# A change to a kernel

A Trainium2 kernel in raw Bass. Each change is traced through the code before it is run; then its result is given, and at the end why.

## The inputs

From the reference program:

~~~python
kernel_name = 'mk_gps_d4_gnn_r32_3acf6d'
~~~

The reference program's inputs, by name, type and shape:

~~~text
x: float32 [3125, 256]
src: int32 [50000]
dst: int32 [50000]
edge_weight: float32 [50000]
node_vec: float32 [3125]
L0_gnn_weight: float32 [256, 256]
L0_gnn_bias: float32 [256]
L0_mix_Wq: float32 [256, 256]
L0_mix_bq: float32 [256]
L0_mix_Wk: float32 [256, 256]
L0_mix_bk: float32 [256]
L0_mix_Wv: float32 [256, 256]
L0_mix_bv: float32 [256]
L0_mix_Wo: float32 [256, 256]
L0_mix_bo: float32 [256]
L0_mix_W1: float32 [256, 1024]
L0_mix_b1: float32 [1024]
L0_mix_W2: float32 [1024, 256]
L0_mix_b2: float32 [256]
L0_mix_ln1_g: float32 [256]
L0_mix_ln1_b: float32 [256]
L0_mix_ln2_g: float32 [256]
L0_mix_ln2_b: float32 [256]
L0_ffn_Wr: float32 [256, 8]
L0_ffn_br: float32 [8]
L0_ffn_W1: float32 [8, 256, 256]
L0_ffn_b1: float32 [8, 256]
L0_ffn_g1: float32 [8, 256]
L0_ffn_be1: float32 [8, 256]
L0_ffn_m1: float32 [8, 256]
L0_ffn_v1: float32 [8, 256]
L0_ffn_W2: float32 [8, 256, 256]
L0_ffn_b2: float32 [8, 256]
L0_ffn_g2: float32 [8, 256]
L0_ffn_be2: float32 [8, 256]
L0_ffn_m2: float32 [8, 256]
L0_ffn_v2: float32 [8, 256]
L0_ffn_Wo: float32 [8, 256, 256]
L0_ffn_bo: float32 [8, 256]
L1_gnn_W1: float32 [512, 256]
L1_gnn_a_src1: float32 [1, 4, 128]
L1_gnn_a_dst1: float32 [1, 4, 128]
L1_gnn_b1: float32 [512]
L1_gnn_W2: float32 [256, 512]
L1_gnn_a_src2: float32 [1, 1, 256]
L1_gnn_a_dst2: float32 [1, 1, 256]
L1_gnn_b2: float32 [256]
L1_mix_kln_weight: float32 [8, 1, 32]
L1_mix_kln_bias: float32 [8, 1, 32]
L1_mix_vln_weight: float32 [8, 1, 32]
L1_mix_vln_bias: float32 [8, 1, 32]
L1_ffn_Wr: float32 [256, 8]
L1_ffn_W1s: float32 [256, 1024]
L1_ffn_b1s: float32 [1024]
L1_ffn_W2s: float32 [1024, 256]
L1_ffn_b2s: float32 [256]
L1_ffn_W1p: float32 [8, 256, 1024]
L1_ffn_b1p: float32 [8, 1024]
L1_ffn_W2p: float32 [8, 1024, 256]
L1_ffn_b2p: float32 [8, 256]
L2_gnn_W1: float32 [256, 256]
L2_gnn_a_src1: float32 [4, 64]
L2_gnn_a_dst1: float32 [4, 64]
L2_gnn_b1: float32 [256]
L2_gnn_W2: float32 [256, 256]
L2_gnn_a_src2: float32 [1, 256]
L2_gnn_a_dst2: float32 [1, 256]
L2_gnn_b2: float32 [256]
L2_mix_t: float32 [4]
L2_mix_w_qkv: float32 [256, 384]
L2_mix_mem_kv: float32 [2, 4, 32, 4]
L2_mix_w_out: float32 [128, 256]
L2_mix_b_out: float32 [256]
L2_mix_g_out: float32 [256]
L2_mix_g_pre: float32 [256]
L2_ffn_attention_mask: float32 [8, 1, 1, 128]
L2_ffn_wr: float32 [256, 1]
L2_ffn_br: float32 [1]
L2_ffn_w1: float32 [256, 1024]
L2_ffn_b1: float32 [1024]
L2_ffn_w2: float32 [1024, 256]
L2_ffn_b2: float32 [256]
L3_gnn_gat_w: float32 [256, 256]
L3_gnn_gat_a_src: float32 [4, 64]
L3_gnn_gat_a_tgt: float32 [4, 64]
L3_gnn_gat_b: float32 [256]
L3_gnn_ln_local_g: float32 [256]
L3_gnn_ln_local_b: float32 [256]
L3_gnn_ln_global_g: float32 [256]
L3_gnn_ln_global_b: float32 [256]
L3_gnn_ln2_g: float32 [256]
L3_gnn_ln2_b: float32 [256]
L3_gnn_in_proj_w: float32 [512, 256]
L3_gnn_conv_w: float32 [256, 4]
L3_gnn_conv_b: float32 [256]
L3_gnn_x_proj_w: float32 [48, 256]
L3_gnn_dt_proj_w: float32 [256, 16]
L3_gnn_dt_proj_b: float32 [256]
L3_gnn_A_log: float32 [256, 16]
L3_gnn_D_param: float32 [256]
L3_gnn_out_proj_w: float32 [256, 256]
L3_gnn_wl: float32 [256, 256]
L3_gnn_wg: float32 [256, 256]
L3_gnn_ff1_w: float32 [512, 256]
L3_gnn_ff1_b: float32 [512]
L3_gnn_ff2_w: float32 [256, 512]
L3_gnn_ff2_b: float32 [256]
L3_mix_Wq: float32 [256, 256]
L3_mix_Wk: float32 [256, 256]
L3_mix_Wv: float32 [256, 256]
L3_mix_Wm: float32 [256, 256]
L3_mix_W1: float32 [512, 512]
L3_mix_W2: float32 [512, 256]
L3_mix_g1: float32 [256]
L3_mix_b1: float32 [256]
L3_mix_g2: float32 [256]
L3_mix_b2: float32 [256]
L3_ffn_gate_w: float32 [256, 8]
L3_ffn_gate_b: float32 [8]
L3_ffn_w1: float32 [8, 256, 1024]
L3_ffn_b1: float32 [8, 1024]
L3_ffn_w2: float32 [8, 1024, 256]
L3_ffn_b2: float32 [8, 256]
~~~

## The kernel

This version passes the check below. Parts that the changes do not touch are left out, as marked.

~~~python
from contextlib import ExitStack
import concourse.bass as bass
from concourse import mybir
from concourse.alu_op_type import AluOpType as ALU
F32 = mybir.dt.float32
BF16 = mybir.dt.bfloat16
I32 = mybir.dt.int32
ACT = mybir.ActivationFunctionType
AX = mybir.AxisListType
ts = bass.ts
N = 3125
E = 50000
D = 256
KD = D // 128
P = 125
# ... lines 16 to 18 left out
NCH = 7
NC = NCH * CW
FE = -(-E // 128)
F = -(-FE // 4) * 4
FB = 28
# ... lines 24 to 47 left out
    def sb(self, name, shape, dt=F32):
        return self.mem.enter_context(self.nc.sbuf_tensor(f"{name}_{self.n}", shape, dt))
    def sem(self, name):
        s = self.nc.alloc_semaphore(f"{name}_{self.n}")
        self.sems.append(s)
        return s
# ... lines 54 to 61 left out
    def __init__(self, eng, sem, base=0):
        self.eng, self.sem, self.base, self.n = eng, sem, base, 0
# ... lines 64 to 71 left out
def norm_cols(nc, G, src, dst, gain=None, shift=None, add=None, unbounded=False):
# ... lines 73 to 185 left out
def rms_cols(nc, G, src, dst, gain, add=None):
    with Stage(nc) as s:
# ... lines 188 to 190 left out
        sq_done, sq_sums, sum_done, root_done, steps, out_done = [
            s.sem(x) for x in ("sq", "sq_sums", "sum", "root", "steps", "out")]
        PS = G.PS
        with nc.Block() as block:
            @block.gpsimd
            def _(pool):
                for i in range(NCH):
                    if i >= 2:
                        pool.wait_ge(sum_done, i - 1)
                    pool.wait_ge(sq_done, i + 1)
                    pool.tensor_tensor(sqs[i % 2][:, :], sq[i % 2][:, 0, :], sq[i % 2][:, 1, :], ALU.add).then_inc(sq_sums, 1)
            @block.tensor
            def _(pe):
                for i in range(NCH):
                    pe.wait_ge(sq_sums, i + 1)
                    if i >= 2:
                        pe.wait_ge(root_done, i - 1)
                    pe.matmul(PS[:, i % 2, 0:CW], G.ones[:, :], sqs[i % 2][:, :], start=True, stop=True).then_inc(sum_done, 1)
# ... lines 209 to 223 left out
            def _(v):
                c = Chain(v, steps)
                for i in range(NCH):
# ... lines 227 to 230 left out
                    to = dst if add is None else tmp
# ... lines 232 to 240 left out
def dense_cols(nc, G, src, kc, w, mo, out, bias=None, func=ACT.Identity, add=None, kp=128, mp=128):
    NB = min(mo, 4)
    with Stage(nc) as s:
        W = s.sb("W", [kp, kc, mo * mp])
        B = bias if bias is not None else s.sb("B", [mp, mo])
        loaded, mm_done, out_done, zeroed = [s.sem(x) for x in ("loaded", "mm", "out", "zeroed")]
        with nc.Block() as block:
            @block.sync
            def _(sp):
                sp.dma_start(W[:, :, :], w.rearrange("(k p) m -> p k m", p=kp)).then_inc(loaded, 16)
# ... lines 251 to 271 left out
                def _(v):
                    evacuate(v, lambda i, m: v.scalar_tensor_tensor(
                        out=out[:, m, ts(i, CW)], in0=G.PS[0:mp, m % NB, 0:CW], scalar=B[:, m:m + 1],
                        in1=add[:, m, ts(i, CW)], op0=ALU.add, op1=ALU.add))
            else:
                @block.scalar
                def _(act):
                    evacuate(act, lambda i, m: act.activation(
                        out[:, m, ts(i, CW)], G.PS[0:mp, m % NB, 0:CW], func, bias=B[:, m:m + 1]))
def project_rows(nc, G, src, kc, parts, M, dst, bias=(), kp=128, mul=None, store=None):
    with Stage(nc) as s:
        W = s.sb("W", [kp, kc, M])
        B = s.sb("B", [P, M]) if bias else None
        loaded, mm_done, out_done, stored = [s.sem(x) for x in ("loaded", "mm", "out", "stored")]
        n_loads = 16 * (len(parts) + len(bias))
        with nc.Block() as block:
# ... lines 288 to 311 left out
            def _(v):
                v.sem_inc(out_done, U)
                v.wait_ge(loaded, n_loads)
                for i in range(T // U):
                    for u in range(U):
                        t = i * U + u
                        v.wait_ge(mm_done, U + t + 1)
                        to = dst[:, ts(t, 1), :].rearrange("p a m -> p (a m)")
# ... lines 320 to 326 left out
def rows_to_cols(nc, G, rows, M, dst, add=False):
    mo = M // 128
    with Stage(nc) as s:
        turned, out_done = [s.sem(x) for x in ("turned", "out")]
        with nc.Block() as block:
            @block.tensor
            def _(pe):
                pe.sem_inc(turned, U)
                for i in range(T // U):
                    for u in range(U):
                        pe.wait_ge(out_done, i * U + u + 1)
                        for m in range(mo):
                            mm = pe.transpose(G.PS[:, u, m * P:(m + 1) * P], rows[:, i * U + u, ts(m, 128)], G.ident[0:P, 0:P])
                        mm.then_inc(turned, 1)
            @block.vector
            def _(v):
# ... lines 343 to 345 left out
                for i in range(T // U):
                    for u in range(U):
                        t = i * U + u
                        v.wait_ge(turned, U + t + 1)
                        ps = G.PS[:, u, 0:mo * P].rearrange("p (m n) -> p m n", m=mo)
# ... lines 351 to 355 left out
def elu_to_cols(nc, G, rows, M, dst):
    mo = M // 128
    with Stage(nc) as s:
        low, up = [[s.sb(f"{x}{j}", [128, mo, P]) for j in range(4)] for x in ("low", "up")]
        turned, low_done, up_done, exp_done, out_done = [s.sem(x) for x in ("turned", "low", "up", "exp", "out")]
        PS = G.PS
        with nc.Block() as block:
# ... lines 363 to 372 left out
            def _(act):
                for t in range(T):
                    ps = PS[:, t % 6, 0:mo * P].rearrange("p (m n) -> p m n", m=mo)
# ... lines 376 to 398 left out
def spread_gate(nc, G, gates, n, dram):
    W = T * n
    turns = [(a, min(120, W - a)) for a in range(0, W, 120)]
    with Stage(nc) as s:
        R = s.sb("R", [128, len(turns), P])
        turned, copied, stored = [s.sem(x) for x in ("turned", "copied", "stored")]
        flat = gates.rearrange("p t e -> p (t e)")
        with nc.Block() as block:
            @block.tensor
            def _(pe):
                for j, (a, w) in enumerate(turns):
                    pe.transpose(G.PS[0:w, j, 0:P], flat[:, a:a + w], G.ident[0:P, 0:P]).then_inc(turned, 1)
            @block.vector
            def _(v):
                for j, (a, w) in enumerate(turns):
                    v.wait_ge(turned, j + 1)
                    v.tensor_copy(R[0:w, j, :], G.PS[0:w, j, 0:P]).then_inc(copied, 1)
            @block.sync
            def _(sp):
                sp.wait_ge(copied, len(turns))
                done = 0
# ... lines 420 to 439 left out
def ffn(nc, G, src, kc, w1, b1, w2, b2, F, func, out, base=None, chunks=range(NCH), weights=None, load=True, beside=Idle(), late=False):
    MH = F // 128
    with Stage(nc) as s:
# ... lines 443 to 445 left out
        Y = s.sb("Y", [128, KD, CW])
        up_done, h_done, down_done, y_done, out_done = [s.sem(x) for x in ("up", "h", "down", "y", "out")]
        with nc.Block() as block:
            @block.sync
            def _(sp):
                for k in range(kc if load else 0):
                    sp.dma_start(W1[:, k, :], w1[ts(k, 128), :]).then_inc(wt.up_here, 16)
                beside.sync(sp)
            @block.gpsimd
            def _(pool):
                beside.gpsimd(pool)
# ... lines 457 to 501 left out
            def _(v):
# ... lines 503 to 505 left out
                for i, c in enumerate(chunks):
                    if not late:
                        v.wait_ge(down_done, 4 + (i + 1) * MH)
                        for o in range(KD):
                            to = Y[:, o, :] if base is not False else out[:, o, ts(c, CW)]
# ... lines 511 to 560 left out
        stored, turned, out_done = [s.sem(x) for x in ("stored", "turned", "out")]
# ... lines 562 to 568 left out
            def _(sp):
                store(sp, 0)
                sp.wait_ge(stored, 16 * (T // U))
            @block.scalar
            def _(act):
                store(act, 1)
                act.wait_ge(stored, 16 * (T // U))
            @block.tensor
            def _(pe):
                for t in range(T):
                    if t >= 6:
                        pe.wait_ge(out_done, t - 5)
                    for m in range(KD):
                        mm = pe.transpose(G.PS[0:P, t % 6, ts(m, 128)], by_row[:, m, :, t], G.ident[:, :])
                    mm.then_inc(turned, 1)
            @block.vector
            def _(v):
                for t in range(T):
                    v.wait_ge(turned, t + 1)
                    v.tensor_copy(rows[:, t, :], G.PS[0:P, t % 6, 0:D]).then_inc(out_done, 1)
def cols_to_rows(nc, G, src, rows, kb=KD):
    with Stage(nc) as s:
        turned, out_done = [s.sem(x) for x in ("turned", "out")]
# ... lines 592 to 613 left out
        steps, ready, exp_done = [s.sem(x) for x in ("steps", "ready", "exp")]
# ... lines 615 to 626 left out
            def _(act):
                act.wait_ge(ready, 1)
                act.activation(L[:, :, :], L[:, :, :], ACT.Exp).then_inc(exp_done, 1)
def route(nc, G, L, n, top, S, put, take, gate, tile_expert):
    with Stage(nc) as s:
# ... lines 632 to 634 left out
        base, tiles, ends = s.sb("base", [P, n]), s.sb("tiles", [P, n]), s.sb("ends", [P, n])
        spare_i, kept = s.sb("spare_i", [P, T], I32), s.sb("kept", [P, T])
        NT = tile_expert.shape[1] if tile_expert is not None else n
        tile_no, tile_i, owner = s.sb("tile_no", [1, NT]), s.sb("tile_i", [1, NT], I32), s.sb("owner", [1, NT])
        steps, ready, mm_done, made = [s.sem(x) for x in ("steps", "ready", "mm", "made")]
# ... lines 640 to 642 left out
            def _(pool):
                pool.iota(spare_i[:, :], pattern=[[P, T]], base=NT * S, channel_multiplier=1).then_inc(made, 1)
                pool.iota(tile_i[:, :], pattern=[[1, NT]], base=0, channel_multiplier=0).then_inc(made, 1)
# ... lines 646 to 713 left out
            def _(pe):
                pe.wait_ge(ready, 1)
                flat = sel[:, :, :].rearrange("p t e -> p (t e)")
                pe.matmul(G.PS[0:P, 0, 0:T * n], G.upto[:, :], flat, start=True, stop=True).then_inc(mm_done, 1)
                pe.matmul(G.PS[0:P, 1, 0:T * n], G.ones[0:P, 0:P], flat, start=True, stop=True).then_inc(mm_done, 1)
class Spread(Idle):
    def __init__(self, G, s, put, top, far):
        self.G, self.put, self.top, self.far = G, put, top, far
# ... lines 722 to 724 left out
        G = self.G
# ... lines 726 to 744 left out
        self.G, self.take, self.gate, self.top, self.n_rows = G, take, gate, top, n_rows
        self.Y = [s.sb(f"expert_rows{a}", [P, T, D]) for a in range(top)]
        self.moved, self.steps = [s.sem(f"collect_moved{i}") for i in range(T // U)], s.sem("collect_steps")
# ... lines 748 to 770 left out
            def _(pe):
                r.tensor(pe)
            @block.vector
            def _(v):
                r.vector_first(v)
            @block.gpsimd
            def _(pool):
                r.gpsimd(pool)
def experts_ffn(nc, G, w1, b1, w2, b2, F, func, n, S, NT, tile_expert):
    MH, RB = F // 128, S // 128
    with Stage(nc) as s:
# ... lines 782 to 784 left out
        H, Y = s.sb("H", [128, MH, S]), [s.sb(f"Y{j}", [128, RB, D]) for j in range(2)]
# ... lines 786 to 885 left out
            def _(pool):
                r.gpsimd(pool)
            @block.vector
            def _(v):
                r.vector_first(v)
                for i in range(T // U):
                    r.add_up(v, i)
        rows_to_cols(nc, G, r.Y[0], D, G.xT, add=True)
def routed_ffn(nc, G, I, wr, br, experts, n, top, func, S, shared=None):
# ... lines 895 to 919 left out
def bn_ffn(nc, G, I, out, n_exp=8):
    names = ["W1", "W2", "Wo"]
    w = [I["L0_ffn_" + x] for x in names]
    with Stage(nc) as s:
# ... lines 924 to 930 left out
        Y = s.sb("Y", [128, KD, CW])
        steps, ready, root = [s.sem(x) for x in ("steps", "ready", "root")]
        loaded, gate_here = [[s.sem(f"{x}{j}") for j in range(2)] for x in ("loaded", "gate_here")]
        up_done, h_done, y_mm, y_done, out_done, exp_done, cur_done = [
            s.sem(x) for x in ("up", "h", "ymm", "y", "out", "expert", "cur")]
        V = lambda x: G.small("L0_ffn_" + x)
        with nc.Block() as block:
# ... lines 938 to 947 left out
            def _(pool):
                for r in range(n_exp // 2):
                    for j in range(2):
# ... lines 951 to 954 left out
                        pool.dma_start(g_sb[j][:, :], bass.AP(row.tensor, row.offset, [[0, 128], [1, NC]])).then_inc(gate_here[j], 16)
# ... lines 956 to 1030 left out
class Ranking(Idle):
    def __init__(self, G, s, key, dst):
        self.G, self.key, self.dst = G, key, dst
        self.row, self.junk = s.sb("row", [P, N]), s.sb("junk", [P, N])
        self.part, self.turned_key = s.sb("part", [P, 4, T]), s.sb("turned_key", [T, P])
        self.turned, self.copied, self.stored, self.loaded, self.cleared, self.done = [s.sem("rank_" + x) for x in (
# ... lines 1037 to 1069 left out
        G = self.G
# ... lines 1071 to 1079 left out
        turned, copied, spread, steps = [s.sem(x) for x in ("turned", "copied", "spread", "steps")]
        with nc.Block() as block:
            @block.tensor
            def _(pe):
                pe.transpose(G.PS[0:T, 0, 0:P], gate, G.ident[0:P, 0:P]).then_inc(turned, 1)
                pe.wait_ge(copied, 1)
                for t in range(T):
                    pe.matmul(G.PS[:, 1 + t // 4, ts(t % 4, P)], G.ident[0:T, t:t + 1].to_broadcast([T, 128]), row[:, :],
                              start=True, stop=True).then_inc(spread, 1)
# ... lines 1089 to 1101 left out
        steps = s.sem("steps")
        with nc.Block() as block:
            @block.vector
            def _(v):
                fn(Chain(v, steps), v)
def top_k_ffn(nc, G, I):
    kept = N // 2 - 1
    with Stage(nc) as s:
        L, R = s.sb("L", [P, T, 1]), s.sb("R", [P, T])
        flat = L[:, :, :].rearrange("p t a -> p (t a)")
        neg = s.sb("neg", [P, T])
        norm_cols(nc, G, G.xT, G.xn)
        project_rows(nc, G, G.xn, KD, [(I["L2_ffn_wr"], 0)], 1, L, [(I["L2_ffn_br"], 0)])
        vec_steps(nc, lambda c, v: c(v.tensor_scalar(neg[:, :], flat, -1.0, None, ALU.mult)))
        Y = s.sb("Y", [128, KD, NC])
        p = lambda a: I["L2_ffn_" + a]
        with Stage(nc) as s2:
            ffn(nc, G, G.xn, KD, p("w1"), G.small("L2_ffn_b1"), p("w2"), G.small("L2_ffn_b2"), 1024, ACT.Gelu_apprx_tanh, Y,
                beside=Ranking(G, s2, neg, R), late=True)
        def steps(c, v):
            c(v.tensor_scalar(R[:, :], R[:, :], float(kept), None, ALU.is_lt))
# ... lines 1123 to 1149 stand in the diff
        S = s.sb("S", [128, kb])
        zeroed, all_done, steps = [s.sem(x) for x in ("zeroed", "all", "steps")]
        with nc.Block() as block:
            @block.gpsimd
            def _(pool):
                pool.memset(Z[:, :], 0.0).then_inc(zeroed, 1)
            @block.tensor
# ... lines 1157 to 1188 left out
def attend_cols(nc, G, q, kv, ksum, out, kb=KD, add=None):
    with Stage(nc) as s:
        den = s.sb("den", [128, kb, NC]) if ksum is not None else None
        mm_done, ln_done, den_done, out_done = [s.sem(x) for x in ("mm", "ln", "den", "out")]
        first = NCH if ksum is not None else 0
        PS = G.PS
        with nc.Block() as block:
# ... lines 1196 to 1207 left out
            if ksum is not None:
                @block.scalar
                def _(act):
# ... lines 1211 to 1214 left out
                    for i in range(NCH):
                        act.wait_ge(ln_done, i + 1)
                        act.activation(den[:, :, ts(i, CW)], den[:, :, ts(i, CW)], ACT.Exp, scale=-1.0).then_inc(den_done, 1)
# ... lines 1218 to 1230 left out
flat3 = lambda a: a[:, :, :].rearrange("p a b -> p (a b)")
def copy_cols(nc, dst, src):
    vec_steps(nc, lambda c, v: c(v.tensor_copy(dst, src)))
def add_cols(nc, dst, src):
    vec_steps(nc, lambda c, v: c(v.tensor_tensor(dst, dst, src, ALU.add)))
def key_value_sums(nc, G, wk, wv, bk, bv, kv, ksum):
    V0, RS = D, 4
    with Stage(nc) as s:
        W = s.sb("W", [128, KD, 2 * D])
        B = s.sb("B", [P, 2 * D]) if bk is not None else None
        R = [s.sb(f"R{j}", [P, D + 2 * 129]) for j in range(RS)]
        low = [s.sb(f"low{j}", [P, D]) for j in range(RS)]
        S = s.sb("S", [128, KD])
        loaded, made, mm_done, moved, low_done, exp_done, key_done, summed, steps = [
            s.sem(x) for x in ("loaded", "made", "mm", "moved", "low", "exp", "key", "summed", "steps")]
# ... lines 1246 to 1248 left out
        with nc.Block() as block:
            @block.sync
            def _(sp):
                sp.dma_start(W[:, :, 0:D], wk.rearrange("(k p) m -> p k m", p=128)).then_inc(loaded, 16)
                sp.dma_start(W[:, :, D:2 * D], wv.rearrange("(k p) m -> p k m", p=128)).then_inc(loaded, 16)
                if bk is not None:
                    sp.dma_start(B[:, 0:D], over(bk, P)).then_inc(loaded, 16)
                    sp.dma_start(B[:, D:2 * D], over(bv, P)).then_inc(loaded, 16)
            @block.gpsimd
            def _(pool):
                for r in R:
                    pool.memset(r[:, V0:], 1.0).then_inc(made, 1)
# ... lines 1261 to 1280 left out
            def _(act):
                for t in range(T):
                    act.wait_ge(low_done, t + 1)
                    act.activation(low[t % RS][:, :], low[t % RS][:, :], ACT.Exp).then_inc(exp_done, 1)
            @block.vector
            def _(v):
                def evacuate(t):
                    r, ps = R[t % RS], PS[0:P, 2 + t % RS, :]
# ... lines 1289 to 1292 left out
                    if B is not None:
                        v.tensor_tensor(r[:, 0:D], ps[:, 0:D], B[:, 0:D], ALU.add).then_inc(steps, 1)
                        v.tensor_tensor(values(r), ps[:, D:2 * D].rearrange("p (b c) -> p b c", b=KD),
                                        B[:, D:2 * D].rearrange("p (b c) -> p b c", b=KD), ALU.add).then_inc(moved, 1)
                    else:
                        v.tensor_copy(r[:, 0:D], ps[:, 0:D]).then_inc(steps, 1)
                        v.tensor_copy(values(r), ps[:, D:2 * D].rearrange("p (b c) -> p b c", b=KD)).then_inc(moved, 1)
                    v.wait_ge(steps, t + 1)
                    v.tensor_scalar(low[t % RS][:, :], r[:, 0:D], 0.0, None, ALU.min).then_inc(low_done, 1)
# ... lines 1302 to 1322 left out
    dense_cols(nc, G, G.xn, KD, wq, KD, q, bias=bq)
# ... lines 1324 to 1334 left out
        norm_cols(nc, G, b, b, gain=G.vec("L0_mix_ln1_g"), shift=G.vec("L0_mix_ln1_b"))
        ffn(nc, G, b, KD, p("W1"), G.small("L0_mix_b1"), p("W2"), G.small("L0_mix_b2"), 1024, ACT.Relu, a, base=b, beside=beside)
        norm_cols(nc, G, a, G.xT, gain=G.vec("L0_mix_ln2_g"), shift=G.vec("L0_mix_ln2_b"), add=G.xT)
# ... lines 1338 to 1353 left out
                def _(sp):
                    for j, name in enumerate(("kln_weight", "kln_bias", "vln_weight", "vln_bias")):
                        sp.dma_start(wb[:, j, :], over(p(name), P)).then_inc(loaded, 16)
# ... lines 1357 to 1374 left out
                def _(act):
                    act.wait_ge(ready, 1)
                    act.activation(st[:, :], st[:, :], ACT.Sqrt, scale=1.0 / 31).then_inc(root, 1)
            outer_sums(nc, G, R, sq, kv, scale=1.0 / N)
        attend_cols(nc, G, G.xn, kv, None, o, add=G.xn)
        add_cols(nc, flat3(G.xT), flat3(o))
def mix2(nc, G, I):
    p = lambda n: I["L2_mix_" + n]
    HID = 128
    with Stage(nc) as s:
# ... lines 1385 to 1388 left out
        with Stage(nc) as s2:
            R = s2.sb("R", [P, T, 3 * HID])
# ... lines 1391 to 1403 left out
                def _(sp):
                    for j in range(2):
                        sp.dma_start(mem[:, j, :], p("mem_kv")[j].rearrange("h d n -> n (h d)")).then_inc(loaded, 16)
# ... lines 1407 to 1432 left out
                def _(pe):
                    pe.wait_ge(ready, 1)
                    pe.transpose(G.PS[:, 0, 0:P], top[:, :], G.ident[0:P, 0:P]).then_inc(turned, 1)
                    pe.wait_ge(ready, 2)
                    pe.matmul(G.PS[:, 1, 0:HID], G.ones[:, :], tr[:, :], start=True, stop=True).then_inc(turned, 1)
                @block.scalar
                def _(act):
                    act.wait_ge(ready, 3)
                    act.activation(R[:, :, 0:HID], R[:, :, 0:HID], ACT.Exp).then_inc(exp_done, 1)
                    act.activation(K, K, ACT.Exp).then_inc(exp_done, 1)
                    act.activation(mem[:, 0, :], mem[:, 0, :], ACT.Exp).then_inc(exp_done, 1)
# ... lines 1444 to 1452 left out
        attend_cols(nc, G, q, ctxm, None, q, kb=1)
# ... lines 1454 to 1465 left out
        norm_cols(nc, G, msg, msg, gain=G.vec("L3_mix_g1"), shift=G.vec("L3_mix_b1"))
        copy_cols(nc, cat[:, 0:2, :], G.xn[:, :, :])
        ffn(nc, G, cat, 4, p("W1"), G.zero, p("W2"), G.zero, 512, ACT.Relu, q, base=False)
        norm_cols(nc, G, q, G.xT, gain=G.vec("L3_mix_g2"), shift=G.vec("L3_mix_b2"), add=G.xT)
# ... lines 1470 to 1474 left out
        self.G = G
# ... lines 1476 to 1489 left out
        for i, (wt, _, W, H, a_src, a_dst) in enumerate(self.layers):
# ... lines 1491 to 1499 left out
        for i, (_, kc, W, H, _, _) in enumerate(self.layers):
# ... lines 1501 to 1507 left out
        for i, (_, kc, _, H, _, _) in enumerate(self.layers):
# ... lines 1509 to 1511 left out
        for i, (_, kc, _, H, _, _) in enumerate(self.layers):
# ... lines 1513 to 1517 left out
        self.G, self.now = G, FE - later
# ... lines 1519 to 1534 left out
def sort_edges(nc, G, I, scatter):
    MAGIC = 12582912.0
    NBATCH, NQ, GB = F // FB, F // 4, FB // 4
    with Stage(nc) as s:
# ... lines 1539 to 1549 left out
        ranks, base, place = [s.sb(x, [128, F]) for x in ("ranks", "base", "place")]
        place_i, tile_i = scatter.place, s.sb("tile_i", [128, FB], I32)
# ... lines 1552 to 1559 left out
        made, loaded, filled, turned, steps, hot, tallied, deg, summed = [s.sem(x) for x in (
            "made", "loaded", "filled", "turned", "steps", "hot", "tallied", "deg", "summed")]
# ... lines 1562 to 1681 left out
            def _(act):
                scores.load(act)
                for q in range(NQ):
                    act.wait_ge(hotT_mm, q + 1)
                    if q >= 2:
                        act.wait_ge(looked, q - 1)
                    act.activation(ohT[q % 2][:, :, :].rearrange("p f e -> p (f e)"), PS[0:P, 6 + q % 2, :], ACT.Copy).then_inc(hotT_out, 1)
# ... lines 1689 to 1818 left out
        steps, ready, turned, stored, moved = [s.sem(x) for x in ("steps", "ready", "turned", "stored", "moved")]
# ... lines 1820 to 1892 left out
            def _(sp):
                sp.dma_start(G.first_rows.rearrange("(t p) a -> p t a", p=P), G.first_at[:, :].unsqueeze(2)).then_inc(stored, 16)
                sp.wait_ge(ready, 3)
                sp.dma_start(G.slo_row.rearrange("(c t q) -> t c q", c=CT, t=TT), sloT[:, :, :]).then_inc(stored, 16)
                sp.wait_ge(ready, 4)
                sp.dma_start(G.hi_mask[:, :], mask[:, :, :].rearrange("p j b -> p (j b)")).then_inc(stored, 16)
                sp.wait_ge(stored, 48)
            @block.gpsimd
            def _(pool):
                pool.wait_ge(stored, 48)
                pool.wait_ge(ready, 5)
                for g in range(CT):
                    pool.indirect_dma_start(G.tile_first[:, g:g + 1], None, G.first_rows[:, :],
                                            bass.IndirectOffsetOnAxis(ap=first_i[:, g:g + 1], axis=0)).then_inc(moved, 16)
                pool.wait_ge(moved, 16 * CT)
def edge_weights(nc, G, AL, H, TW, loops, everywhere, sums, spare=None):
# ... lines 1909 to 1911 left out
    with Stage(nc) as s:
# ... lines 1913 to 1920 left out
        Z, B = [s.sb(x, [TT, CT, H, 128]) for x in ("Z", "B")]
# ... lines 1922 to 1926 left out
        far, apart = s.sb("far", [P, 512], BF16) if H > 1 else None, s.sem("apart")
        hot_odd = s.sem("hot_odd")
        split, hot, gathered, taken, summed, steps, dmoved, dgot, dload, zturned, tail, ready, rows_done, exp_done, back, out = [
            s.sem(x) for x in ("split", "hot", "gathered", "taken", "summed", "steps", "dmoved", "dgot", "dload", "zturned", "tail",
                               "ready", "rows", "exp", "back", "out")]
# ... lines 1932 to 2137 left out
class EdgeSums:
    def __init__(self, G, s, table, W, H, TW, acc, slots, room=None, bank=0, banks=None, split=None):
        self.G, self.table, self.W, self.H, self.TW, self.acc, self.slots = G, table, W, H, TW, acc, slots
# ... lines 2141 to 2153 left out
        self.summed, self.put, self.hot_done, self.tails, self.low, self.high = [s.sem("edge_" + x) for x in (
            "summed", "put", "hot", "tails", "low", "high")]
# ... lines 2156 to 2191 left out
        _, blocks_of = nc.values_load_multi_w_load_instructions(
            self.G.bucket[0:1, ts(b, TB)], engines=[mybir.EngineType.DVE], min_val=0, max_val=T - 1,
            skip_runtime_bounds_check_because="a count of at most T - 1 comparisons that hold")
        return blocks_of
    def add(self, v, g, b):
# ... lines 2197 to 2200 left out
        to = self.acc[:, ts(b, 1), 0:self.WH].rearrange("p a w -> p (a w)")
        if self.wide:
            to = to.rearrange("p (a w) -> p a w", a=2)
# ... lines 2204 to 2223 left out
def aggregate(nc, G, sums, early=0, own=None, ranking=None):
    NB = ET // TB
    with Stage(nc) as s:
        own_here = s.sem("own")
        with nc.Block() as block:
            @block.sync
            def _(sp):
                if ranking:
                    ranking.sync(sp)
                if own is not None:
                    sp.dma_start(own[:, :, :], sums.table.rearrange("(t p) d -> p t d", p=P)).then_inc(own_here, 16)
                    sp.wait_ge(own_here, 16)
            @block.gpsimd
            def _(pool):
                for g in range(early, ET):
                    sums.gather(pool, g)
            @block.scalar
            def _(act):
                for g in range(ET):
                    sums.scalar(act, g)
            @block.vector
            def _(v):
# ... lines 2246 to 2249 left out
                to = sums.targets(nc, 0)
                sums.scale(v, 0)
                for b in range(NB):
# ... lines 2253 to 2259 left out
                    to = to_next
# ... lines 2261 to 2265 left out
            def _(pe):
                if ranking:
                    ranking.tensor(pe)
                for g in range(ET):
                    sums.tensor(pe, g)
def table_rows(nc, G, src, kc, w, W, table, wa=None, H=0, AL=None, mul=None, acc=None, park=()):
    pair = W + 2 * H > 512
    NB = 4 if pair else 6
    with Stage(nc) as s:
        Wt = s.sb("Wt", [128, kc, W + 2 * H])
        B = [s.sb(f"B{j}", [P, U, W]) for j in range(2)]
        loaded, mm_done, out_done, scores = [s.sem(x) for x in ("loaded", "mm", "out", "scores")]
# ... lines 2278 to 2285 left out
        with nc.Block() as block:
# ... lines 2287 to 2297 left out
            def _(act):
                store(act, 1)
            if acc is not None:
                @block.gpsimd
                def _(pool):
                    pool.memset(acc[:, :, :], 0.0)
# ... lines 2304 to 2321 left out
            def _(v):
                for t in range(T):
                    b, i = t % NB, t // U
                    to = B[i % 2][:, t % U, :]
# ... lines 2326 to 2328 left out
                    if H:
                        ps = G.PS[0:P, 2 * b + 1, 0:2 * H] if pair else G.PS[0:P, b, W:W + 2 * H]
                        v.tensor_copy(AL[:, t, :], ps).then_inc(scores, 1)
                    ps = G.PS[0:P, 2 * b if pair else b, 0:W]
                    if mul is not None:
                        v.tensor_scalar(to, ps, mul[:, t:t + 1], None, ALU.mult).then_inc(out_done, 1)
                    else:
                        v.tensor_copy(to, ps).then_inc(out_done, 1)
def gat(nc, G, layer, src, kc, w, W, H, bias, acc, slots, loops=False, eps=0.0, everywhere=False, room=None, spare=None):
    C, HT = W // H, H * (1 + loops)
    table = G.table[0:N * W].rearrange("(n w) -> n w", w=W)
    with Stage(nc) as s:
        AL, TW = s.sb("AL", [P, T, 2 * H]), s.sb("TW", [128, ET, HT])
        table_rows(nc, G, src, kc, w, W, table, G.wa[layer], H, AL, acc=acc)
# ... lines 2343 to 2349 left out
        steps, ready, exp_done, loaded = [s.sem(x) for x in ("steps", "ready", "exp", "loaded")]
        with nc.Block() as block:
            @block.sync
            def _(sp):
                sp.dma_start(Bw[:, :], over(bias, P)).then_inc(loaded, 16)
            @block.scalar
            def _(act):
                if loops:
                    act.wait_ge(ready, 1)
                    act.activation(M[:, :, :], M[:, :, :], ACT.Exp).then_inc(exp_done, 1)
                    act.activation(ws[:, :, :], ws[:, :, :], ACT.Exp).then_inc(exp_done, 1)
# ... lines 2361 to 2405 left out
        steps, root = s.sem("steps"), s.sem("root")
# ... lines 2407 to 2410 left out
            def _(v):
                v.tensor_tensor(key[:, :], G.out_deg[:, :], G.noise[:, :], ALU.add).then_inc(steps, 1)
                v.tensor_scalar(dg[:, 0, :], G.out_deg[:, :], 1.0, None, ALU.max).then_inc(steps, 1)
                v.tensor_scalar(dg[:, 1, :], G.in_deg[:, :], 1.0, None, ALU.max).then_inc(steps, 1)
                v.wait_ge(root, 1)
                v.reciprocal(dg[:, :, :], dg[:, :, :]).then_inc(steps, 1)
            @block.scalar
            def _(act):
                act.wait_ge(steps, 3)
                act.activation(dg[:, :, :], dg[:, :, :], ACT.Sqrt).then_inc(root, 1)
        table_rows(nc, G, G.xn, KD, I["L0_gnn_weight"], D, table, mul=dg[:, 0, :], acc=acc)
        aggregate(nc, G, sums, ranking=ranking)
# ... lines 2423 to 2425 left out
            def _(sp):
                sp.dma_start(Bw[:, :], over(I["L0_gnn_bias"], P)).then_inc(loaded, 16)
            @block.vector
            def _(v):
                v.tensor_copy(G.place[:, :], place[:, :])
                c = Chain(v, last)
                c(v.tensor_tensor(acc[:, :, :], acc[:, :, :], dg[:, 1, :].unsqueeze(2).to_broadcast([P, T, D]), ALU.mult))
                v.wait_ge(loaded, 16)
                c(v.tensor_tensor(acc[:, :, :], acc[:, :, :], Bw[:, :].unsqueeze(1).to_broadcast([P, T, D]), ALU.add))
        rows_to_cols(nc, G, acc, D, G.xT, add=True)
def far_to_cols(nc, G, far, M, dst):
    mo = M // 128
    with Stage(nc) as s:
        X = s.sb("X", [P, T, M])
        turned, out_done = s.sem("turned"), s.sem("out")
        got = [s.sem(f"got{i}") for i in range(T // U)]
        to = dst[:, :, 0:N].rearrange("p m (q t) -> p m q t", t=T)
        def fetch(eng, half):
            for i in range(half, T // U, 2):
                eng.dma_start(X[:, i * U:(i + 1) * U, :],
                              far.rearrange("(p t) d -> p t d", t=T)[:, i * U:(i + 1) * U, :]).then_inc(got[i], 16)
        with nc.Block() as block:
            @block.sync
            def _(sp):
                fetch(sp, 0)
            @block.scalar
            def _(act):
                fetch(act, 1)
# ... lines 2454 to 2464 left out
            def _(v):
                v.memset(dst[:, :, N:NC], 0.0)
                for t in range(T):
                    v.wait_ge(turned, t + 1)
                    v.tensor_copy(to[:, :, :, t],
                                  G.PS[:, t % U, 0:mo * P].rearrange("p (m n) -> p m n", m=mo)).then_inc(out_done, 1)
def gnn1(nc, G, I):
    p = lambda n: I["L1_gnn_" + n]
    with Stage(nc) as s:
        acc = s.sb("acc", [P, T, 516])
        gat(nc, G, 0, G.xn, KD, p("W1_T"), 512, 4, p("b1"), acc, 24, eps=1e-16)
        h = s.sb("h", [128, 4, NC])
        elu_to_cols(nc, G, acc[:, :, 0:512], 512, h)
        acc2 = acc[:, :, 0:D + 1]
        gat(nc, G, 1, h, 4, p("W2_T"), D, 1, p("b2"), acc2, 48, eps=1e-16, room=flat3(h), spare=acc[:, :, 260:388])
        rows_to_cols(nc, G, acc2[:, :, 0:D], D, G.xT, add=True)
def gnn2(nc, G, I):
    p = lambda n: I["L2_gnn_" + n]
    with Stage(nc) as s:
        room = s.sb("room", [128, 24 * (D + 8)])
        h = room[:, 0:KD * NC].rearrange("p (a b) -> p a b", a=KD)
        with Stage(nc) as s2:
            acc = s2.sb("acc", [P, T, D + 8])
            gat(nc, G, 2, G.xn, KD, p("W1"), D, 4, p("b1"), acc, 24, loops=True, room=room)
            elu_to_cols(nc, G, acc[:, :, 0:D], D, h)
# ... lines 2490 to 2496 stand in the diff
        turned, out_done = s.sem("turned"), s.sem("out")
        with nc.Block() as block:
            @block.gpsimd
            def _(pool):
                for t in range(T):
                    pool.indirect_dma_start(rows[:, t, :], None, far[:, :],
                                            bass.IndirectOffsetOnAxis(ap=index[:, t:t + 1], axis=0)).then_inc(got[t // U], 16)
            @block.tensor
            def _(pe):
                for t in range(T):
                    if t % U == 0:
                        pe.wait_ge(got[t // U], 16 * U)
                    if t >= 6:
                        pe.wait_ge(out_done, t - 5)
                    for m in range(KD):
                        mm = pe.transpose(G.PS[:, t % 6, m * P:(m + 1) * P], rows[:, t, ts(m, 128)], G.ident[0:P, 0:P])
                    mm.then_inc(turned, 1)
            @block.vector
            def _(v):
# ... lines 2516 to 2530 stand in the diff
        with nc.Block() as block:
            @block.scalar
            def _(act):
                act.activation(x, x, func).then_inc(done, 1)
def conv(nc, G, src, w, b, out):
    taps = 4
    with Stage(nc) as s:
        Wc = s.sb("Wc", [128, KD, taps])
        loaded, steps = s.sem("loaded"), s.sem("steps")
        with nc.Block() as block:
            @block.sync
            def _(sp):
                sp.dma_start(Wc[:, :, :], w.rearrange("(k p) j -> p k j", p=128)).then_inc(loaded, 16)
# ... lines 2544 to 2554 left out
def softplus_cols(nc, G, x):
    with Stage(nc) as s:
        y, l, d = [[s.sb(f"{n}{j}", [128, KD, CW]) for j in range(2)] for n in ("y", "l", "d")]
        exp_done, ln_done, steps, out_done, mags = [s.sem(n) for n in ("exp", "ln", "steps", "out", "mags")]
        with nc.Block() as block:
            @block.scalar
            def _(act):
                def fill(i):
# ... lines 2563 to 2566 left out
                    act.activation(y[i % 2][:, :, :], d[i % 2][:, :, :], ACT.Exp, scale=-1.0).then_inc(exp_done, 1)
# ... lines 2568 to 2592 left out
def step_projections(nc, G, xc, w, dt_w, dt_b, X, dt):
    R = 16
# ... lines 2595 to 2600 left out
            def _(pool):
                pool.memset(W[:, :, :], 0.0).then_inc(zeroed, 1)
                pool.memset(V[:, :], 0.0).then_inc(zeroed, 1)
            @block.sync
            def _(sp):
                sp.wait_ge(zeroed, 2)
                for j in range(3):
                    sp.dma_start(W[:, :, 32 * j:32 * j + R], w[:, j * R:(j + 1) * R].rearrange("(k p) m -> p k m", p=128)).then_inc(loaded, 16)
                sp.dma_start(V[0:R, :], dt_w).then_inc(loaded, 16)
# ... lines 2610 to 2629 left out
            def _(v):
                for i in range(NCH):
                    v.wait_ge(x_mm, i + 1)
                    v.tensor_copy(X[:, ts(i, CW)], PS[:, i % 2, 0:CW]).then_inc(x_done, 1)
            @block.scalar
            def _(act):
                for i in range(NCH):
                    for m in range(KD):
                        act.wait_ge(dt_mm, 2 * i + m + 1)
                        act.activation(dt[:, m, ts(i, CW)], PS[:, 2 + 2 * (i % 2) + m, 0:CW], ACT.Identity, bias=dt_b[:, m:m + 1]).then_inc(dt_done, 1)
def state_scan(nc, G, xc, dt, X, z, A_log, Dp, S, y, acc, make_sums):
    UN = S * KD
    with Stage(nc) as s:
# ... lines 2643 to 2647 left out
        loaded, a_done, cleared, dA_done, u_done, dB_done, h_done, last_done, hc_done, spread, summed, y_steps, out_done = [
            s.sem(x) for x in ("loaded", "a", "cleared", "dA", "u", "dB", "h", "last", "hc", "spread", "summed",
                               "y", "out")]
        PS = G.PS
        sums, acc_clear, NB = make_sums(s), s.sem("acc_clear"), ET // TB
        with nc.Block() as block:
            @block.gpsimd
            def _(pool):
                pool.memset(acc[:, :, :], 0.0).then_inc(acc_clear, 1)
                for g in range(ET):
                    sums.gather(pool, g)
            @block.sync
            def _(sp):
                sp.dma_start(A[:, :, :], A_log.rearrange("(k p) s -> p k s", p=128)).then_inc(loaded, 16)
            @block.scalar
            def _(act):
                act.wait_ge(loaded, 16)
                act.activation(A[:, :, :], A[:, :, :], ACT.Exp).then_inc(a_done, 1)
# ... lines 2666 to 2669 left out
                for m in range(NCH * S):
                    i, t = divmod(m, S)
                    for k in range(KD):
# ... lines 2673 to 2677 left out
                        act.activation(dA[n % 4][:, :], dt[:, k, ts(i, CW)], ACT.Exp, scale=A[:, k, t:t + 1]).then_inc(dA_done, 1)
# ... lines 2679 to 2707 left out
            def _(v):
# ... lines 2709 to 2741 left out
                to = sums.targets(nc, 0)
                sums.scale(v, 0)
                for m in range(NCH * S):
# ... lines 2745 to 2771 left out
                    to = to_next
# ... lines 2773 to 2777 left out
        steps, loaded = s.sem("steps"), s.sem("loaded")
        with nc.Block() as block:
            @block.sync
            def _(sp):
                sp.dma_start(Bw[:, :], over(bias, P)).then_inc(loaded, 16)
# ... lines 2783 to 2792 left out
def gnn3(nc, G, I):
    p = lambda n: I["L3_gnn_" + n]
    S, R = 16, 16
    far = G.far[0:N * D].rearrange("(n w) -> n w", w=D)
# ... lines 2797 to 2801 left out
    with Stage(nc) as s:
        place_i = G.place
# ... lines 2804 to 2809 left out
        with Stage(nc) as s2:
# ... lines 2811 to 2826 left out
            state_scan(nc, G, xc, dt, X, z, p("A_log"), G.vec("L3_gnn_D_param"), S, xc, acc, beside)
# ... lines 2828 to 2830 left out
            with nc.Block() as block:
                @block.sync
                def _(sp):
                    sp.dma_start(G.kept[2], flat3(local)).then_inc(restored, 16)
                    sp.dma_start(flat3(G.xn), G.kept[1]).then_inc(restored, 16)
                    sp.dma_start(flat3(G.xT), G.kept[0]).then_inc(restored, 16)
            dense_cols(nc, G, xc, KD, p("out_proj_w_T"), KD, z)
            finish(nc, G, z, far)
            with Stage(nc) as s3:
                s3.sem("all_back")
                with nc.Block() as block:
# ... lines 2842 to 2859 stand in the diff
        act_cols(nc, g[:, :, :], ACT.Sigmoid)
        def blend(c, v):
            c(v.tensor_tensor(flat3(hl), flat3(hl), flat3(ha), ALU.subtract))
            c(v.tensor_tensor(flat3(hl), flat3(hl), flat3(g), ALU.mult))
            c(v.tensor_tensor(flat3(hl), flat3(hl), flat3(ha), ALU.add))
        vec_steps(nc, blend)
        ffn(nc, G, hl, KD, p("ff1_w_T"), G.small("L3_gnn_ff1_b"), p("ff2_w_T"), G.small("L3_gnn_ff2_b"), 512, ACT.Relu, g, base=hl)
        norm_cols(nc, G, g, G.xT, gain=G.vec("L3_gnn_ln2_g"), shift=G.vec("L3_gnn_ln2_b"), add=G.xT)
GNN = {2: gnn1, 4: gnn2, 6: gnn3}
MIX = {2: mix1, 4: mix2, 6: mix3}
def build(nc, I, out):
    class G:
        pass
    with ExitStack() as mem:
        mem.enter_context(nc.allow_non_contiguous_dma(reason="biases, a feature to a partition"))
        sb = lambda name, shape, dt=F32: mem.enter_context(nc.sbuf_tensor(name, shape, dt))
        G.xx = sb("xx", [128, 2 * KD, NC])
        G.xT, G.xn = G.xx[:, 0:KD, :], G.xx[:, KD:2 * KD, :]
        G.ident, G.ones, G.mean = sb("ident", [128, 128]), sb("ones", [128, 128]), sb("mean", [128, 128])
        G.blockmask, G.before, G.upto = sb("blockmask", [128, 128]), sb("before", [P, P]), sb("upto", [P, P])
# ... lines 2880 to 2885 left out
        dram = lambda name, shape, dt=F32: nc.dram_tensor(name, shape, dt, kind="Internal").ap()
# ... lines 2887 to 2893 left out
        G.vectors, G.vec = vectors, lambda name: vectors[:, VECTORS.index(name), :]
# ... lines 2895 to 2898 left out
        G.table = dram("table", (N * 512,))
        G.wa = [dram(f"wa{i}", (kc * 128, 2 * h)) for i, (kc, h) in enumerate(((2, 4), (4, 1), (2, 4), (2, 1), (2, 4)))]
        G.slo_row, G.hi_mask = dram("slo_row", (ET * 128,), BF16), dram("hi_mask", (128, ET * T), BF16)
        G.dst_row = dram("dst_row", (-(-E // 512) * 512,))
        G.first_rows = dram("first_rows", (N, 1), I32)
        G.fills = {h: dram(f"fill{h}", ((ET + T) * 128, h)) for h in (1, 4)}
        G.first_at, G.tile_first = sb("first_at", [P, T], I32), sb("tile_first", [TT, CT], I32)
        G.keep, G.edge_of = sb("keep", [TT, CT, 128], BF16), sb("edge_of", [TT, CT, 129], BF16)
        G.in_first, G.in_last = sb("in_first", [TT, CT, 128], BF16), sb("in_last", [TT, CT, 128], BF16)
# ... lines 2908 to 2914 stand in the diff
            if k == 0:
                with Stage(nc) as s:
                    scatter = Scatter(G, s, 126)
                    sort_edges(nc, G, I, scatter)
                    norm_cols(nc, G, G.xT, G.xn)
                    mix0(nc, G, I, scatter)
                edge_views(nc, G)
                gnn0(nc, G, I)
            elif k in MIX:
                norm_cols(nc, G, G.xT, G.xn)
                GNN[k](nc, G, I)
                MIX[k](nc, G, I)
            if k == 1:
                with Stage(nc) as s:
                    L = s.sb("L", [P, T, 8])
                    norm_cols(nc, G, G.xT, G.xn)
# ... lines 2931 to 2960 left out
~~~

## The check

Each version is built for the chip and then run in the instruction-level simulator with its race detector on. The run must end, and the outputs must be finite and agree with the reference within bounds. A version can fail by a data race, a semaphore race, a deadlock, NaN or inf, wrong values, a read of memory that it has not written, or a refusal by the build. The simulator fills memory that was never written with NaN and refuses most reads of bytes that still belong to an earlier tile.

## Change 1, to the kernel above

~~~diff
--- before.py
+++ after.py
@@ -1123,27 +1123,39 @@
             c(v.tensor_tensor(flat, flat, R[:, :], ALU.mult))
         vec_steps(nc, steps)
         gated_add(nc, G, flat, Y, G.xT)
-def elu_like(nc, x, n, plus_one):
-    p = x.shape[0]
+def elu_like(nc, x, n, plus_one, add=None):
+    p, pieces = x.shape[0], 7
+    w = n // pieces
     with Stage(nc) as s:
         m = s.sb("m", [p, n])
-        low, e = s.sem("low"), s.sem("exp")
-        steps = s.sem("steps")
-        with nc.Block() as block:
-            @block.vector
-            def _(v):
-                v.tensor_scalar(m[:, :], x, 0.0, None, ALU.min).then_inc(low, 1)
-                v.wait_ge(e, 1)
-                if plus_one:
-                    v.scalar_tensor_tensor(out=x, in0=x, scalar=0.0, in1=m[:, :], op0=ALU.max, op1=ALU.add).then_inc(steps, 1)
-                else:
-                    v.tensor_scalar(m[:, :], m[:, :], -1.0, None, ALU.add).then_inc(steps, 1)
-                    v.wait_ge(steps, 1)
-                    v.scalar_tensor_tensor(out=x, in0=x, scalar=0.0, in1=m[:, :], op0=ALU.max, op1=ALU.add).then_inc(steps, 1)
+        low, e, added = s.sem("low"), s.sem("exp"), s.sem("added")
+        with nc.Block() as block:
+            @block.vector
+            def _(v):
+                def lower(i):
+                    if add is not None:
+                        v.tensor_tensor(x[:, ts(i, w)], x[:, ts(i, w)], add[:, ts(i, w)], ALU.add).then_inc(added, 1)
+                        v.wait_ge(added, i + 1)
+                    v.tensor_scalar(m[:, ts(i, w)], x[:, ts(i, w)], 0.0, None, ALU.min).then_inc(low, 1)
+                def join(i):
+                    v.wait_ge(e, i + 1)
+                    if plus_one:
+                        v.scalar_tensor_tensor(out=x[:, ts(i, w)], in0=x[:, ts(i, w)], scalar=0.0, in1=m[:, ts(i, w)],
+                                               op0=ALU.max, op1=ALU.add)
+                    else:
+                        v.scalar_tensor_tensor(out=x[:, ts(i, w)], in0=m[:, ts(i, w)], scalar=-1.0, in1=x[:, ts(i, w)],
+                                               op0=ALU.add, op1=ALU.max)
+                lower(0)
+                lower(1)
+                for i in range(pieces):
+                    if i + 2 < pieces:
+                        lower(i + 2)
+                    join(i)
             @block.scalar
             def _(act):
-                act.wait_ge(low, 1)
-                act.activation(m[:, :], m[:, :], ACT.Exp).then_inc(e, 1)
+                for i in range(pieces):
+                    act.wait_ge(low, i + 1)
+                    act.activation(m[:, ts(i, w)], m[:, ts(i, w)], ACT.Exp).then_inc(e, 1)
 def outer_sums(nc, G, Kr, Vr, dst, ksum=None, kb=KD, extra=None, scale=1.0):
     with Stage(nc) as s:
         Z = s.sb("Z", [P, 128])
@@ -2490,7 +2502,7 @@
         acc = s.sb("acc2", [P, T, D + 2])
         gat(nc, G, 3, h, KD, p("W2"), D, 1, p("b2"), acc, 40, loops=True)
         rows_to_cols(nc, G, acc[:, :, 0:D], D, G.xT, add=True)
-def gather_to_cols(nc, G, far, index, dst):
+def gather_to_cols(nc, G, far, index, base, dst):
     with Stage(nc) as s:
         rows = s.sb("rows", [P, T, D])
         got = [s.sem(f"got{i}") for i in range(T // U)]
@@ -2516,15 +2528,7 @@
                 for t in range(T):
                     v.wait_ge(turned, t + 1)
                     ps = G.PS[:, t % 6, 0:KD * P].rearrange("p (m n) -> p m n", m=KD)
-                    v.tensor_tensor(dst[:, :, ts(t, P)], dst[:, :, ts(t, P)], ps, ALU.add).then_inc(out_done, 1)
-def dma(nc, to, of):
-    with Stage(nc) as s:
-        done = s.sem("done")
-        with nc.Block() as block:
-            @block.sync
-            def _(sp):
-                sp.dma_start(to, of).then_inc(done, 16)
-                sp.wait_ge(done, 16)
+                    v.tensor_tensor(dst[:, :, ts(t, P)], base[:, :, ts(t, P)], ps, ALU.add).then_inc(out_done, 1)
 def act_cols(nc, x, func):
     with Stage(nc) as s:
         done = s.sem("done")
@@ -2842,18 +2846,21 @@
                     @block.sync
                     def _(sp):
                         sp.wait_ge(restored, 48)
+        hl, ha, g = [s.sb(x, [128, KD, NC]) for x in ("hl", "ha", "g")]
+        local_back = s.sem("local_back")
+        with nc.Block() as block:
+            @block.sync
+            def _(sp):
+                sp.dma_start(flat3(hl), G.kept[2]).then_inc(local_back, 16)
+        gather_to_cols(nc, G, far, place_i, G.xn, ha)
+        norm_cols(nc, G, ha, ha, gain=G.vec("L3_gnn_ln_global_g"), shift=G.vec("L3_gnn_ln_global_b"), unbounded=True)
         with Stage(nc) as s2:
-            ha = s2.sb("ha", [128, KD, NC])
-            copy_cols(nc, flat3(ha), flat3(G.xn))
-            gather_to_cols(nc, G, far, place_i, ha)
-            norm_cols(nc, G, ha, ha, gain=G.vec("L3_gnn_ln_global_g"), shift=G.vec("L3_gnn_ln_global_b"), unbounded=True)
-            dma(nc, G.aside, flat3(ha))
-        hl = s.sb("hl", [128, KD, NC])
-        dma(nc, flat3(hl), G.kept[2])
-        ha, g = s.sb("ha", [128, KD, NC]), s.sb("g", [128, KD, NC])
-        dma(nc, flat3(ha), G.aside)
-        add_cols(nc, flat3(hl), flat3(G.xn))
-        elu_like(nc, flat3(hl), KD * NC, False)
+            s2.sem("all_back")
+            with nc.Block() as block:
+                @block.sync
+                def _(sp):
+                    sp.wait_ge(local_back, 16)
+        elu_like(nc, flat3(hl), KD * NC, False, add=flat3(G.xn))
         norm_cols(nc, G, hl, hl, gain=G.vec("L3_gnn_ln_local_g"), shift=G.vec("L3_gnn_ln_local_b"))
         dense_cols(nc, G, hl, KD, p("wl_T"), KD, g)
         dense_cols(nc, G, ha, KD, p("wg_T"), KD, g, add=g)
@@ -2908,7 +2915,7 @@
         G.ends_run, G.pad = sb("ends_run", [TT, CT, 128], BF16), sb("pad", [TT, CT, 128], BF16)
         G.cont, G.gates = sb("cont", [4, ET + 1], BF16), sb("gates", [4, 2, ET], BF16)
         G.slots, G.results = dram("slots", (24 * 384 + N, D)), dram("results", (24 * 384, D))
-        G.aside, G.kept, G.far = dram("aside", (128, KD * NC)), dram("kept", (3, 128, KD * NC)), dram("far", (N * D,))
+        G.kept, G.far = dram("kept", (3, 128, KD * NC)), dram("far", (N * D,))
         setup(nc, G, I["x"])
         p = lambda name: I[name]
         for k in range(BLOCKS):
~~~

### Trace

1. The diff, in order.
   - `elu_like` gains `add=None` and works in 7 pieces of `w = n // 7`. Semaphores are `low`, `exp` and `added`; `steps` goes. Its buffers are `x`, `m` and `add`.
   - `gather_to_cols` gains `base`. The vector add now reads `base` and writes `dst`, where it previously read and wrote `dst`.
   - `dma()` is removed.
   - `gnn3` allocates `hl`, `ha`, `g` together before the gather, starts the load of `hl` with `local_back`, and waits for it in a later stage. The copy of `G.xn` into `ha`, the trip through `G.aside` and `add_cols` are removed.
   - `G.aside` is dropped.

2. `elu_like`, shapes. `KD * NC` is 2 · 7 · CW, so 7 pieces of w = 2·CW cover it with no remainder. Any other caller stands in omitted lines, and its `n` cannot be checked here.

3. `elu_like`, semaphores. `lower(0)` raises `added` to 1, waits for 1, then raises `low` to 1. `lower(1)` takes both to 2. At i = 0, `lower(2)` takes them to 3 and `join(0)` waits for `e` >= 1. At i = 4, `lower(6)` reaches 7 and `join(4)` waits for 5. At i = 6 there is only `join(6)`, waiting for `e` >= 7. Scalar waits for `low` >= i + 1 and raises `e` to i + 1. Can the two engines block each other? Scalar piece i needs only `lower(i)`, which is issued ahead of `join(i)`, so there is no cycle. Each semaphore has one incrementing engine.

4. `elu_like`, data. The Trainium skill's Vector page says that a same-engine read after write is not safe without a semaphore. The add into `x` followed by the min is covered by `v.wait_ge(added, i + 1)`. In `join`, `x` piece i was covered by that same wait, and `m` piece i comes from the Exp through `e`. The form `max(m - 1, x)`: for x > 0, m is 1, giving max(0, x) = x. For x <= 0, exp(x) - 1 >= x, giving exp(x) - 1. This equals the old result. The operands are fp32 in SBUF on VectorE, which is legal.

5. `local_back`. The load `sp.dma_start(flat3(hl), G.kept[2])` is issued after `sp.wait_ge(restored, 48)`, which covers the store into `G.kept[2]`. The first reader of `hl` printed is `elu_like`, preceded by `sp.wait_ge(local_back, 16)` in its own stage. The intermediate gather and norm name `ha`, `G.xn` and `far`, not `hl`. What a Stage does on exit is left out; the same shape of late wait is used for `restored`. All NC columns of `hl` come from `kept[2]`, which is [128, KD·NC].

6. Space. `hl`, `ha`, `g` are live during the gather with `rows` [P, 25, 256], 25600 bytes per partition. Previously the same three tiles were live with `m` of KD·NC fp32 in `elu_like`. With CW = 448, if that is the value, `m` is 25088 bytes, about 512 bytes less than `rows`. The full total cannot be formed from the printed lines.

7. `gather_to_cols`, ordering. For each t the vector waits for `turned` >= t + 1 and raises `out_done`; PE waits for `out_done` >= t - 5 from t = 6. These lines are unchanged. `base` is `G.xn`, whose reload is covered by `restored` >= 48. `ps` is a single PSUM input and `base` is SBUF, so the operand rule on PSUM holds.

8. `gather_to_cols`, coverage of `dst`. The write is `dst[:, :, ts(t, P)]` with P = 125 and T = 25 (N = 3125).
   - t = 0 writes columns 0 to 124.
   - t = 12 writes 1500 to 1624.
   - t = 24 writes 3000 to 3124.

   Columns 3125 to NC - 1 are not written. Is NC larger than 3125? NC is 7·CW, and 3125 is not a multiple of 7, so CW must be at least 447 for the nodes to fit. That gives at least 4 extra columns. `far_to_cols` confirms the padding with `v.memset(dst[:, :, N:NC], 0.0)`.

9. Does any other line fill those columns of `ha`? In the old code, `copy_cols(nc, flat3(ha), flat3(G.xn))` filled all KD·NC elements, padding included, and the gather then added onto the first 3125 columns. That copy is gone. Inside `gather_to_cols`, gpsimd issues only the indirect loads into `rows`, tensor issues only transposes into PSUM, and the vector body goes from `def _(v):` straight to the `for t` loop. No memset stands there. In `gnn3`, between the allocation of `ha` and the norm, the only other write is the DMA into `hl`. The padding columns of `ha` therefore have no writer under that name.

10. Is the padding read? `norm_cols(nc, G, ha, ha, ...)` follows directly. Its body is left out, so the exact access is not visible. The column routines whose lines are printed run over NCH chunks of CW: `rms_cols` sums `sq[i % 2][:, 0, :]` and multiplies `sqs` into `PS[:, i % 2, 0:CW]` for i up to 6. With 7 chunks, chunk 6 spans 6·CW to NC - 1 and includes columns 3125 onward. If the norm left padding alone, `dense_cols(nc, G, ha, KD, ...)` would meet it next: its evacuation writes `out[:, m, ts(i, CW)]` from full `0:CW` banks, so its products need all CW columns of `ha`.

11. Could the bytes be harmless? They are either never written, hence NaN, or left from a tile of the closed stage above, whose read the simulator refuses. In the norm, column sums keep a NaN in its own column, so real nodes might be unaffected, but the read itself is already a failure.

12. Weighing. The pieces of `elu_like`, the late wait on `local_back` and the dropped `G.aside` show no fault in the printed lines. The missing padding of `ha` is met on every schedule, at the last chunk of the global norm, before anything later in the block. The forecast is a refused read of unwritten or stale bytes; the remaining doubt lies in the unprinted body of `norm_cols`.

Verdict before the run: it reads memory that it has not written, or goes out of bounds (chance of passing: 5 in 100).

### Result

The version read memory that it had not written, or went out of bounds.

~~~text
RuntimeError: Attempt to read data for sbuf tensor ha_90 (id: 598) accessed memory that's potentially conflicting with
  - z_93 (line 49, 
~~~

## Trying a fix

Step 9 found this: the refused read of `ha_90` (id 598) meets the padding columns `N:NC` that nothing writes any more, so they still belong to `z_93`. The message is cut after "(line 49,". The repair must supply the padding that `copy_cols` took from `G.xn`.

~~~diff
--- before.py
+++ after.py
@@ -2526,4 +2526,5 @@
             @block.vector
             def _(v):
+                v.tensor_copy(dst[:, :, N:NC], base[:, :, N:NC])
                 for t in range(T):
                     v.wait_ge(turned, t + 1)
~~~

The copy writes columns `N:NC` and the loop writes 0 to 3124, so `ha` is whole and its padding equals that of the old version. The copy touches no column of the loop and raises no semaphore; like the memset in `far_to_cols`, it relies on the block's end. No tile is added. The remaining risks are a late fault at `local_back` and an `elu_like` caller in left-out lines whose `n` is no multiple of 7. A pass is likely. Chance of passing: 86 in 100.

The patched version passed the check.

The run confirms that the missing padding was the only fault this check met. It settles nothing for a chip, as the patched version was not run on one, and it tests no other hunk alone. The patch cures the fault: the padding of `ha` again equals that of `G.xn`. It gives up no part of the change and adds no wait.

## Why change 1 failed

The rule comes from the stated check: most reads are refused while their bytes still belong to an earlier tile. A tile that a later routine reads whole, with reads of the kind that the check refuses, therefore has to be written whole first, padding included. Before the change `copy_cols(nc, flat3(ha), flat3(G.xn))` protected these lines.

Chip: not run. Stale bytes would be used as padding. Matmul keeps moving columns apart, so node columns may survive, but the unprinted consumers leave this unsettled.

The trace in hindsight. The forecast was right. Steps 8 and 9 decided it and hold. Step 4's "This equals the old result" is true in exact arithmetic only: in fp32 a rounded `exp(x) - 1` can fall below a small negative x, and there the new form gives x. Step 6 rested on an assumed CW of 448, as it said, and formed no total. Step 10 rested on the left-out body of `norm_cols`, inferring a full-chunk read from `rms_cols` and the `CW` slices in `dense_cols`. The result settles that some read of `ha` reaches bytes it does not own, and settles step 11's alternative in favour of bytes of an earlier tile. Since the patched version passed with one added line, the open points on `local_back`, the pieces of `elu_like` and the space total did not fail the check.

To carry over. When a whole-tile copy followed by an in-place add becomes one add from a separate base, compare the columns the add writes with the columns the next routine reads, padding included.
